# A change to a kernel

A Trainium2 kernel in raw Bass. Each change is traced through the code before it is run; then its result is given, and at the end why.

## The inputs

The reference program's inputs, by name, type and shape:

~~~text
L0_attn_x3d: float32 [2, 1024, 128]
L0_attn_nu_log: float32 [32]
L0_attn_theta_log: float32 [32]
L0_attn_B_re: float32 [32, 128]
L0_attn_B_im: float32 [32, 128]
L0_attn_C_re: float32 [128, 32]
L0_attn_C_im: float32 [128, 32]
L0_attn_D_mat: float32 [128, 128]
L0_attn_W1: float32 [128, 512]
L0_attn_W2: float32 [512, 128]
L0_attn_res_logit: float32 []
L0_ffn_Wr1: float32 [128, 32]
L0_ffn_br1: float32 [32]
L0_ffn_Wr2: float32 [32, 8]
L0_ffn_br2: float32 [8]
L0_ffn_Ws1: float32 [128, 512]
L0_ffn_bs1: float32 [512]
L0_ffn_Ws2: float32 [512, 128]
L0_ffn_bs2: float32 [128]
L0_ffn_We1: float32 [8, 128, 512]
L0_ffn_be1: float32 [8, 512]
L0_ffn_We2: float32 [8, 512, 128]
L0_ffn_be2: float32 [8, 128]
L0_c: float32 [2, 128]
L0_wmod: float32 [128, 768]
L1_attn_input_norm_w: float32 [128]
L1_attn_a_log: float32 [128]
L1_attn_c_out: float32 [128]
L1_attn_d_skip: float32 [128]
L1_attn_ff_norm_w: float32 [128]
L1_attn_ff_fc_w: float32 [256, 128]
L1_attn_ff_proj_w: float32 [128, 256]
L1_ffn_ln1_weight: float32 [128]
L1_ffn_ln1_bias: float32 [128]
L1_ffn_ln2_weight: float32 [128]
L1_ffn_ln2_bias: float32 [128]
L1_ffn_qkv_weight: float32 [192, 128]
L1_ffn_proj_weight: float32 [128, 128]
L1_ffn_router_weight: float32 [128, 8]
L1_ffn_moe_w1: float32 [8, 128, 256]
L1_ffn_moe_w2: float32 [8, 256, 128]
L1_c: float32 [2, 128]
L1_wmod: float32 [128, 768]
~~~

## The kernel

This version passes the check below. Parts that the changes do not touch are left out, as marked.

~~~python
from contextlib import ExitStack
import numpy as np
import concourse.bass as bass
from concourse import mybir
F32 = mybir.dt.float32
F32R = mybir.dt.float32r
I32 = mybir.dt.int32
U32 = mybir.dt.uint32
ALU = mybir.AluOpType
ACT = mybir.ActivationFunctionType
AX = mybir.AxisListType
P = 128
# ... lines 13 to 19 stand in the diff
    return float(high), float(value - float(high))
def adaln_two_layers(nc, A, out):
    B, L, D = A["L0_attn_x3d"].shape
    NS = A["L0_attn_B_re"].shape[0]
    HID = A["L0_attn_W1"].shape[1]
    NJ0 = HID // P
    NE = A["L0_ffn_We1"].shape[0]
# ... lines 27 to 30 left out
    T = B * L
    NT = T // P
    NC = T // CH
    CPB = NC // B
# ... lines 35 to 44 left out
    with ExitStack() as ctx:
        def sb(name, shape, dt=F32):
            return ctx.enter_context(nc.sbuf_tensor(name, shape, dt))
        def sems(names):
            return [ctx.enter_context(nc.semaphore(n)) for n in names.split()]
        X = sb("X", [P, NT, D])
        HT = sb("HT", [P, NT, D])
        Hh = sb("Hh", [P, T], F32R)
        Hl = sb("Hl", [P, T], F32R)
        ACC = sb("ACC", [P, T])
        GT = sb("GT", [P, T])
# ... lines 56 to 60 left out
        AH = sb("AH", [P, RING, CH], F32R)
        AL = sb("AL", [P, RING, CH], F32R)
        def cut(region, at, n):
            return region[:, at:at + n]
        RM = sb("RM", [P, 6144])
        A32 = cut(RM, 0, NJ0 * CH).rearrange("p (j n) -> p j n", j=NJ0)
        WB = [cut(RM, 2048 + CH * n, CH) for n in range(2)]
        MG = [cut(RM, 3072 + CH * n, CH) for n in range(2)]
        GR = cut(RM, 4096, 4 * CH).rearrange("p (g n) -> p g n", g=2)
# ... lines 70 to 93 left out
        MF = sb("MF", [P, 2, 6, B])
# ... lines 95 to 101 left out
        B1 = sb("B1", [P, 1 + NE, NJ0])
# ... lines 103 to 132 left out
        PS = ctx.enter_context(nc.psum_tensor("PS", [P, 8, CH], F32))
# ... lines 134 to 136 left out
        SA, CA, GAT, SBT, CB, GB = range(6)
# ... lines 138 to 140 left out
        gr_in = sems("gr_in0 gr_in1 gr_in2 gr_in3")
        (const, dch, pch, sc_done, modps, mod_done, modr_done, scb_done, gam_in, gam, trig_in, trig, turned, tw_done, tw2_done, modr_cp) = sems(
            "const dch pch sc_done modps mod_done modr_done scb_done gam_in gam trig_in trig turned tw_done tw2_done modr_cp")
        (a_ve, a_rs, a_xn, a_tp, a_h, a_bu, a_u, a_wc, a_ws, a_y, a_yc, a_hid0, a_hid1, a_gel0, a_gel1, a_z, a_t, a_bk, a_x) = sems(
            "a_ve a_rs a_xn a_tp a_h a_bu a_u a_wc a_ws a_y a_yc a_hid0 a_hid1 a_gel0 a_gel1 a_z a_t a_bk a_x")
        (b_ve, b_rs, b_xn, b_tp, b_h, b_hh, b_hl, b_r1, b_rl, b_lg, b_d, b_e, b_t2, b_e2, b_g, b_gt, b_gtc) = sems(
            "b_ve b_rs b_xn b_tp b_h b_hh b_hl b_r1 b_rl b_lg b_d b_e b_t2 b_e2 b_g b_gt b_gtc")
        (w_hi, w_split, m_hid, m_act, m_hi, m_hiv, m_lo, m_out, m_gated, m_wb, m_acc, m_accv) = sems(
            "w_hi w_split m_hid m_act m_hi m_hiv m_lo m_out m_gated m_wb m_acc m_accv")
        (c_be, c_t, c_bk, c_x) = sems("c_be c_t c_bk c_x")
# ... lines 151 to 162 left out
        def tk(c):
            return slice(CH * c, CH * (c + 1))
# ... lines 165 to 174 left out
        steps, blocks, experts = [], [], []
        for layer in range(2):
# ... lines 177 to 195 left out
        NU_ = len(blocks)
        def at_most(k, test):
            return sum(1 for s in steps[:k + 1] if test(s))
        def spreads(k):
            return at_most(k, lambda s: s.ex.e >= 0)
        def pool_sums(k):
            return at_most(k, lambda s: not s.first_of_sum and not s.own_vector)
        def vector_sums(k):
            return at_most(k, lambda s: s.own_vector)
        def wait_sum(eng, k):
            if steps[k].first_of_sum:
                eng.wait_ge(m_gated, k + 1)
            elif steps[k].own_vector:
                eng.wait_ge(m_accv, vector_sums(k))
            else:
                eng.wait_ge(m_acc, pool_sums(k))
        def by_vector(u):
            return u < len(blocks) and blocks[u][0].g in (0,) and u % 3 == 3 - 1
# ... lines 214 to 285 stand in the diff
            def load(dst, src, sem):
                sp.dma_start(dst, src).then_inc(sem, 16)
            with nc.allow_non_contiguous_dma(reason="small parameters"):
                for c in range(2):
                    load(X[:, tsl(c), :], x_rows[:, tsl(c), :], x_in0)
                for g in range(4):
                    load(COL[NS * g:NS * (g + 1), NU:NU + 1], column("L0_attn_nu_log"), col_in)
                    load(COL[NS * g:NS * (g + 1), TH:TH + 1], column("L0_attn_theta_log"), col_in)
                load(COL[:, AL_:AL_ + 1], column("L1_attn_a_log"), col_in)
# ... lines 295 to 324 left out
                load(TR[:, 10, :], A["L1_ffn_proj_weight"], tr2_in)
            def raw(ex):
                s = ex.q % 2
                if ex.q >= 2:
                    sp.wait_ge(w_split, ex.q - 1)
                if ex.e < 0:
                    w1, w2 = A["L0_ffn_Ws1"], A["L0_ffn_Ws2"]
                elif ex.layer == 0:
                    w1, w2 = A["L0_ffn_We1"][ex.e], A["L0_ffn_We2"][ex.e]
                else:
                    w1, w2 = A["L1_ffn_moe_w1"][ex.e], A["L1_ffn_moe_w2"][ex.e]
                load(WRAW[0][s][:, 0:ex.nj * P], w1, raw_in[s])
                load(WRAW[1][s][:, 0:ex.nj * P], w2.rearrange("(p j) n -> p (j n)", j=ex.nj), raw_in[s])
            def rows(g):
                for c in (2 * (g % 2), 2 * (g % 2) + 1):
                    sp.wait_ge(b_gtc if g < 2 else e_gtc, c + 1)
                    if g >= 1 and c % 2 == 0:
# ... lines 342 to 348 stand in the diff
                    rows(rows_after[ex.q])
            for c in range(NC):
                sp.wait_ge(f_o, c + 1)
                sp.dma_start(out_rows[:, tsl(c), :], X[:, tsl(c), :]).then_inc(out_in, 16)
            sp.wait_ge(out_in, 16 * NC)
        @block.gpsimd
        def _(pool):
            linked = [0]
            newest = [None]
            def note(ins, sem, count):
                ins.then_inc(sem, 1)
                newest[0] = (sem, count)
# ... lines 361 to 369 left out
            def root(ve, rs, c):
                pool.wait_ge(ve, c + 1)
                note(nc.gpsimd.tensor_tensor(RS[:, tsl(c)], VE[:, tsl(c)], MH[:, tsl(c)], ALU.pow), rs, c + 1)
# ... lines 373 to 380 left out
            def a_out_sin(c):
                pool.wait_ge(a_u, c + 1)
                if c >= 2:
                    pool.wait_ge(a_z, c - 1)
                note(nc.gpsimd.tensor_tensor(WS[c % 2], TS[:, tk(c % CPB)], U[c % 2], ALU.mult), a_ws, c + 1)
            def rests_of(ex):
                s, at = ex.slot, slice(ex.at, ex.at + ex.nj)
                r1 = WRAW[0][ex.q % 2][:, 0:ex.nj * P].rearrange("p (m j) -> p j m", j=ex.nj)
                r2 = WRAW[1][ex.q % 2][:, 0:ex.nj * P].rearrange("p (j m) -> p j m", j=ex.nj)
                pool.wait_ge(w_hi, 2 * ex.q + 1)
                nc.gpsimd.tensor_tensor(W1l[s][:, at, :], r1, W1h[s][:, at, :].bitcast(F32), ALU.subtract)
                pool.wait_ge(w_hi, 2 * ex.q + 2)
                note(nc.gpsimd.tensor_tensor(W2l[s][:, at, :], r2, W2h[s][:, at, :].bitcast(F32), ALU.subtract),
                     w_split, ex.q + 1)
            def spread(st):
                if st.k >= 2:
                    pool.wait_ge(m_gated, st.k - 1)
                pool.wait_ge(gr_in[st.g], 2 * 16 * (NE // 4))
                pool.wait_ge(*newest[0])
                e = st.ex.e
# ... lines 401 to 416 stand in the diff
                    pool.wait_ge(modr_done, 1)
                b = c // CPB
                link(nc.gpsimd.tensor_tensor(HT[:, tsl(c), :], XN[:, tsl(c % 2), :],
                                             MODR[:, b, scale:scale + 1, :].to_broadcast([P, TPC, D]), ALU.mult))
                note(nc.gpsimd.tensor_tensor(HT[:, tsl(c), :], HT[:, tsl(c), :],
                                             MODR[:, b, shift:shift + 1, :].to_broadcast([P, TPC, D]), ALU.add), mod, c + 1)
            def gate_input(c):
                pool.wait_ge(e_n2, c + 1)
                b = c // CPB
# ... lines 426 to 434 stand in the diff
                e_rs2=lambda c: root(e_ve2, e_rs2, c), e_rs3=lambda c: root(e_ve3, e_rs3, c))
        @block.scalar
        def _(act):
            act.wait_ge(mod_in, 64)
            nc.scalar.activation(SC[:, :, :], CT[:, :, :], ACT.Silu).then_inc(sc_done, 1)
            act.wait_ge(trig_in, 1)
# ... lines 441 to 443 left out
            def evacuate(tp, out_sem, c, dst, bank, scale, bias=0.0):
                act.wait_ge(tp, c + 1)
                nc.scalar.activation(dst, PS[:, bank, :], ACT.Identity, scale=scale, bias=bias).then_inc(out_sem, 1)
            def st_a_h(c):
# ... lines 448 to 451 left out
            def st_a_yc(c):
                act.wait_ge(a_y, c + 1)
                nc.scalar.activation(Y[c % 2], PS[:, bx(c), :], ACT.Copy).then_inc(a_yc, 1)
            def st_a_gel(c, half):
                for j in (2 * half, 2 * half + 1):
                    act.wait_ge(a_hid1 if half else a_hid0, 2 * c + j % 2 + 1)
                    nc.scalar.activation(G0[c % 2][:, j, :], PS[:, bx(c) + j % 2, :], ACT.Gelu_apprx_tanh)\
                        .then_inc(a_gel1 if half else a_gel0, 1)
            def st_b_h(c):
                b = c // CPB
                evacuate(b_tp, b_h, c, hc(c), bx(c), MF[:, 0, CB, b:b + 1], MF[:, 0, SBT, b:b + 1])
                nc.scalar.activation(Hh[:, tk(c)], PS[:, bx(c), :], ACT.Identity, scale=MF[:, 0, CB, b:b + 1],
                                     bias=MF[:, 0, SBT, b:b + 1]).then_inc(b_hh, 1)
            def st_b_rl(c):
                act.wait_ge(b_r1, c + 1)
                nc.scalar.activation(GT[0:NR, tk(c)], PS[0:NR, by(c), :], ACT.Relu, bias=BR1[:, :]).then_inc(b_rl, 1)
# ... lines 468 to 470 left out
            def st_b_e2(c):
                act.wait_ge(b_t2, c + 1)
                nc.scalar.activation(RV[:, 4, tsl(c)], RV[:, 3, tsl(c)], ACT.Tanh, scale=0.25).then_inc(b_e2, 1)
            def st_gtc(gt, gtc, c):
                act.wait_ge(gt, c + 1)
                nc.scalar.activation(GT[0:NE, tk(c)], PS[0:NE, gt_bank(gt, c), 0:CH], ACT.Copy).then_inc(gtc, 1)
            def gt_bank(gt, c):
                return by(c) if gt is b_gt else bx(c)
            def highs_of(ex):
                s, at = ex.slot, slice(ex.at, ex.at + ex.nj)
                r1 = WRAW[0][ex.q % 2][:, 0:ex.nj * P].rearrange("p (m j) -> p j m", j=ex.nj)
                r2 = WRAW[1][ex.q % 2][:, 0:ex.nj * P].rearrange("p (j m) -> p j m", j=ex.nj)
                act.wait_ge(raw_in[ex.q % 2], 32 * (ex.q // 2 + 1))
                if ex.before >= 0:
# ... lines 485 to 510 stand in the diff
                act.wait_ge(turned, 3)
                nc.scalar.activation(TW[:, T_Q0:T_Q0 + 2, :].rearrange("p a b -> p (a b)")[:, 0:QKV], PS[:, 2, 0:QKV], ACT.Copy)
                nc.scalar.activation(TW[:, T_PJ, :], PS[:, 2, QKV:QKV + P], ACT.Copy).then_inc(tw2_done, 1)
            def st_mod_cp(_):
                act.wait_ge(modps, 2)
                for b in range(B):
                    for n in range(2):
                        last = nc.scalar.activation(MODR[:, b, 3 * n:3 * n + 3, :].rearrange("p a b -> p (a b)"),
                                                    PS[:, 2 * b + n, 0:3 * D], ACT.Copy)
                last.then_inc(modr_cp, 1)
            def st_d_g(c):
                for j in range(NF):
                    act.wait_ge(d_fc, NF * c + j + 1)
                    nc.scalar.activation(G1[c % 2][:, j, :], PS[:, bx(c) + j, :], ACT.Silu).then_inc(d_g, 1)
            def st_e_l1(c):
                evacuate(e_tp, e_l1, c, hc(c), bx(c), COL[:, L1W:L1W + 1], COL[:, L1B:L1B + 1])
            def st_e_qv(c):
                for n in range(TPC // 2):
                    act.wait_ge(e_qk, (TPC // 2) * c + n + 1)
                    t = TPC * c + 2 * n
                    nc.scalar.activation(QV[:, t:t + 2, :], PS[:, by(c) - n, 0:2 * QKV].rearrange("p (t n) -> p t n", t=2),
                                         ACT.Copy).then_inc(e_qv, 1)
            def st_e_e(c):
                if c >= CPB:
                    act.wait_ge(e_dd, c - CPB + 1)
                    nc.scalar.activation(ST_[:, c % 2, :], SD[:, c % 2, :], ACT.Tanh,
                                         scale=float(0.5 / np.sqrt(np.float32(HD)))).then_inc(e_e, 1)
            def st_e_l2(c):
# ... lines 539 to 547 stand in the diff
                d_g=st_d_g, e_l1=st_e_l1, e_qv=st_e_qv, e_e=st_e_e,
                e_aot=lambda c: evacuate(e_at, e_aot, c, AOT[c % 2], by(c), 1.0),
                e_l2=st_e_l2, e_ee=lambda c: st_exp(e_d, e_ee, c), e_gtc=lambda c: st_gtc(e_gt, e_gtc, c))
        @block.tensor
        def _(pe):
            def mm(bank, lhsT, rhs, start=True, stop=True, rows=P, cols=slice(0, CH)):
                return nc.tensor.matmul(PS[0:rows, bank, cols], lhsT, rhs, start=start, stop=stop)
            def turn_tiles(bank, src, rows=P):
# ... lines 556 to 560 left out
            for n in range(2):
                for j in range(6):
                    at = (6 * n + j) * B
                    last = mm(3, WMOD[n][:, j * D:(j + 1) * D], SC[:, n, :], cols=slice(at, at + B))
            last.then_inc(modps, 1)
# ... lines 566 to 569 left out
            def st_mod_turn(_):
# ... lines 571 to 577 left out
            def st_mod_mm(_):
# ... lines 579 to 586 left out
            def st_a_tp(c):
# ... lines 588 to 591 left out
            def st_a_bu(c):
# ... lines 593 to 597 left out
            def st_a_y(c):
# ... lines 599 to 602 left out
            def st_a_hid(c, half):
                if c == 0 and half == 0:
                    pe.wait_ge(lru_in, 32)
                pe.wait_ge(a_yc, c + 1)
                for j in (2 * half, 2 * half + 1):
                    if half == 1:
                        pe.wait_ge(a_gel0, 2 * c + j % 2 + 1)
                    mm(bx(c) + j % 2, LW1[:, j * P:(j + 1) * P], Y[c % 2]).then_inc(a_hid1 if half else a_hid0, 1)
# ... lines 611 to 634 left out
            def hidden(u):
                st, j = blocks[u]
                ex, c = st.ex, st.c
                w = slice(ex.at, ex.at + ex.nj)
                if u == ex.start:
                    pe.wait_ge(w_split, ex.q + 1)
                if st.first_of_sum and j == 0:
                    pe.wait_ge(b_hl if ex.layer == 0 else e_hl, c + 1)
                if u == 0:
                    pe.wait_ge(modr_cp, 1)
                if u >= 2:
                    pe.wait_ge(m_act, u - 1)
                mm(u % 2, W1h[ex.slot][:, w, :][:, j, :], Hh[:, tk(c)], stop=False)
                mm(u % 2, W1h[ex.slot][:, w, :][:, j, :], Hl[:, tk(c)], start=False, stop=False)
                mm(u % 2, W1l[ex.slot][:, w, :][:, j, :], Hh[:, tk(c)], start=False).then_inc(m_hid, 1)
            def output(u):
                st, j = blocks[u]
                ex, bank = st.ex, 2 + st.k % 2
                a = ex.at + j
                if j == 0 and st.k >= 2:
                    pe.wait_ge(m_gated, st.k - 1)
                pe.wait_ge(m_lo, u + 1)
# ... lines 657 to 667 stand in the diff
                    pe.wait_ge(e_gtc, c - 1)
                mm(bx(c), BE2[:, :], GT[0:NE, tk(c)]).then_inc(c_be, 1)
            def st_c_bk(c):
                pe.wait_ge(c_t, c + 1)
                turn_tiles(by(c), lambda n: TE[c % 2][:, n * P:(n + 1) * P]).then_inc(c_bk, 1)
            def st_d_tp(c):
                pe.wait_ge(d_nt, c + 1)
                turn_tiles(bx(c), lambda n: HT[:, TPC * c + n, :])
                turn_tiles(by(c), lambda n: xn(c, n)).then_inc(d_tp, 1)
            def st_d_tp2(c):
                pe.wait_ge(d_x1, c + 1)
                turn_tiles(bx(c), lambda n: X1[c % 2][:, n * P:(n + 1) * P]).then_inc(d_tp2, 1)
            def st_d_tp3(c):
                pe.wait_ge(d_n2t, c + 1)
                turn_tiles(by(c), lambda n: xn(c, n)).then_inc(d_tp3, 1)
            def st_d_fc(c):
                pe.wait_ge(d_n2, c + 1)
                for j in range(NF):
                    mm(bx(c) + j, TW[:, T_F0 + j, :], N2[c % 2]).then_inc(d_fc, 1)
# ... lines 687 to 713 left out
            def st_e_tp2(c):
                pe.wait_ge(e_n2, c + 1)
                turn_tiles(by(c), lambda n: xn(c, n)).then_inc(e_tp2, 1)
            def st_e_lg(c):
# ... lines 718 to 720 left out
                last.then_inc(e_lg, 1)
            def st_e_cn(c):
                if c == 0:
                    pe.wait_ge(const, 3)
                pe.wait_ge(e_cs, c + 1)
                flat = "p t e -> p (t e)"
                mm(by(c), UT[:, :], CSO[:, tsl(c), :].rearrange(flat), stop=False, cols=slice(0, NE * TPC))
                mm(by(c), ON[:, :], CS[:, tsl(c), :].rearrange(flat), start=False, cols=slice(0, NE * TPC)).then_inc(e_cn, 1)
            def st_f_bk(c):
                pe.wait_ge(e_gtc, NC)
                wait_sum(pe, last_step[1][c])
# ... lines 732 to 738 stand in the diff
                e_lg=st_e_lg, e_cn=st_e_cn, e_gt=lambda c: st_gt(e_g, e_gt, bx(c), c), f_bk=st_f_bk)
        @block.vector
        def _(dve):
            linked = [0]
            def link(ins):
                linked[0] += 1
                ins.then_inc(dch, 1)
# ... lines 746 to 748 left out
            PI2A, rest = two_part(2.0 * np.pi)
# ... lines 750 to 786 left out
            def rows(buf, c):
                return lambda n: buf[:, TPC * c + n, :]
# ... lines 789 to 794 left out
            def st_a_ve(c):
                dve.wait_ge(x_in0 if c < 2 else x_in1, 32)
                stats(c, rows(X, c), a_ve, 1e-5)
            def st_a_xn(c):
                if c >= 2:
                    dve.wait_ge(b_tp, c - 1)
                normalise(c, xns(c), rows(X, c), a_rs, a_xn)
# ... lines 802 to 866 left out
            def upper_tables(_):
                double(CH)
                input_table(tk(1))
            def small_things(_):
# ... lines 871 to 877 left out
            def st_mod_rows(_):
# ... lines 879 to 882 left out
            def st_a_u(c):
# ... lines 884 to 892 left out
            def st_a_t(c):
# ... lines 894 to 930 left out
                return V.tensor_tensor(GA[:, t4, :], EQ1[:, t4, :], EQ2[:, t4, :], ALU.add)
            def st_b_t2(c):
                link(top_two(b_e, c))
                V.tensor_tensor(RV[:, 3, tsl(c)], M8[:, tsl(c), 1], M8[:, tsl(c), 0], ALU.subtract).then_inc(b_t2, 1)
            def st_b_g(c):
                dve.wait_ge(b_e2, c + 1)
# ... lines 937 to 977 stand in the diff
                link(V.scalar_tensor_tensor(TE[c % 2], PS[:, bx(c), :], COL[:, BS2:BS2 + 1], ACC[:, tk(c)], ALU.add, ALU.add))
                V.tensor_scalar(TE[c % 2], TE[c % 2], MF[:, 0, GB, c // CPB:c // CPB + 1], None, ALU.mult).then_inc(c_t, 1)
            def st_d_ve(c):
                dve.wait_ge(c_x, c + 1)
                stats(c, rows(X, c), d_ve, 1e-5)
            def st_d_ve2(c):
                dve.wait_ge(d_ht, c + 1)
                stats(c, rows(HT, c), d_ve2, 1e-6, rms=True)
            def st_d_x1(c):
                dve.wait_ge(d_nf, c + 1)
# ... lines 988 to 990 left out
                if c >= 1:
                    dve.wait_ge(d_x1, c)
                link(V.scalar_tensor_tensor(SK, NFM[p], COL[:, DS:DS + 1], PS[:, bx(c), :], ALU.mult, ALU.add))
                dve.wait_ge(d_hs, c + 1)
                V.scalar_tensor_tensor(X1[p], HS[p], COL[:, CO:CO + 1], SK, ALU.mult, ALU.add).then_inc(d_x1, 1)
# ... lines 996 to 1053 left out
            def st_e_cs(c):
# ... lines 1055 to 1063 left out
                last.then_inc(e_cs, 1)
# ... lines 1065 to 1069 left out
            def st_e_g(c):
                dve.wait_ge(e_cn, c + 1)
                before = PS[:, by(c), 0:NE * TPC].rearrange("p (t e) -> p t e", e=NE)
                link(V.tensor_scalar(KEEP[:, tsl(c), :], before, CAP, None, ALU.is_lt))
                V.tensor_tensor(GA[:, tsl(c), :], GA[:, tsl(c), :], KEEP[:, tsl(c), :], ALU.mult).then_inc(e_g, 1)
            def st_f_o(c):
                dve.wait_ge(f_bk, c + 1)
# ... lines 1077 to 1084 stand in the diff
                d_xn=lambda c: normalise(c, xns(c), rows(X, c), d_rs, d_xn), d_ve2=st_d_ve2,
                d_nt=lambda c: normalise(c, xns(c), rows(HT, c), d_rs2, d_nt, rms=True), d_x1=st_d_x1, d_ve3=st_d_ve3,
                d_n2t=lambda c: normalise(c, xns(c), xns(c), d_rs3, d_n2t, rms=True), d_u=st_d_u,
                d_x=lambda c: add_x(c, d_bk, d_x), e_ve=st_e_ve, e_xn=lambda c: normalise(c, xns(c), rows(X, c), e_rs, e_xn),
                e_ve2=st_e_ve2, e_n1=lambda c: normalise(c, xns(c), rows(HT, c), e_rs2, e_n1), e_dd=st_e_dd, e_ao=st_e_ao,
                e_h1=st_e_h1, e_n2=lambda c: normalise(c, xns(c), rows(HT, c), e_rs3, e_n2), e_hl=lambda c: st_hl(e_hh, e_hl, c),
                e_d=lambda c: st_logits(e_lg, e_d, c), e_cs=st_e_cs, e_g=st_e_g, f_o=st_f_o)
# ... lines 1092 to 1110 left out
~~~

## The check

Each version is built for the chip and then run in the instruction-level simulator with its race detector on. The run must end, and the outputs must be finite and agree with the reference within bounds. A version can fail by a data race, a semaphore race, a deadlock, NaN or inf, wrong values, a read of memory that it has not written, or a refusal by the build. The simulator fills memory that was never written with NaN and refuses most reads of bytes that still belong to an earlier tile.

## Change 1, to the kernel above

~~~diff
--- before.py
+++ after.py
@@ -13,7 +13,6 @@
 CH = 512
 TPC = CH // P
 RING = 6
-LAG = 4
 def two_part(value, bits=12):
     high = np.float32(value)
     high = (high.view(np.uint32) & np.uint32(0xFFFFFFFF << (24 - bits) & 0xFFFFFFFF)).view(np.float32)
@@ -214,72 +213,150 @@
         def highs(u):
             return sum(1 for n in range(u + 1) if not by_vector(n))
         last_step = [[max(s.k for s in steps if s.ex.layer == n and s.c == c) for c in range(NC)] for n in range(2)]
-        gates = {s.last + LAG: s for s in steps}
-        spreading = {s.last + LAG - 1: s for s in steps if s.ex.e >= 0}
-        sums = {s.last + LAG + 1: s for s in steps if not s.first_of_sum}
-        splitting, u = {}, -1
-        for ex in experts[2:]:
-            u = max(ex.start - 5, experts[ex.before].last + LAG + 1, u + 1)
-            assert u <= ex.start
-            splitting[u] = ex
-        COST = dict(a_ve=1.4, a_u=1.5, a_ws=1.3, a_y=2.6, a_yc=0.6, a_hid0=1.7, a_hid1=1.7, a_gel0=1.1, a_gel1=1.1, a_z=3.4, a_t=1.2,
-                    a_x=0.6, b_ve=1.4, b_h=1.3, b_hl=0.6, b_r1=0.6, b_rl=0.6, b_lg=0.5, b_d=0.5, b_e=1.7, b_t2=2.5, b_e2=0.4, b_g=0.7,
-                    b_gt=0.4, b_gtc=0.6, c_t=1.2, c_x=0.6, d_ve=1.4, d_ht=2.5, d_ve2=1.5, d_tp=2.0, d_nf=0.6, d_x1=2.0, d_x1t=0.6,
-                    d_ve3=1.5, d_n2=0.6, d_fc=1.7, d_g=1.1, d_pj=1.7, d_u=1.2, d_x=0.6, e_ve=1.4, e_mod=2.5, e_ve2=1.4, e_l1=0.7,
-                    e_qk=1.5, e_qv=0.8, e_dd=5.0, e_e=0.5, e_ao=4.0, e_aot=0.6, e_pj=1.4, e_h1=2.0, e_l2=1.3, e_hl=0.6, e_lg=0.5,
-                    e_d=0.5, e_ee=1.7, e_cs=4.5, e_cn=0.4, e_g=0.4, e_gt=0.4, e_gtc=0.6)
+        def stages(text):
+            return {n: float(t) for n, t in (pair.split(":") for pair in text.split())}
+        TIMES = {
+            "PE": stages("a_tp:0.9 a_bu:1.9 a_y:1.9 a_hid0:1.9 a_hid1:1.9 a_z:3.6 a_bk:0.9 b_tp:0.9 b_r1:1.0 b_lg:0.5 b_gt:0.5 c_be:1.0 "
+                         "c_bk:0.9 d_tp:1.8 d_tp2:0.9 d_tp3:0.9 d_fc:1.9 d_pj:1.9 d_bk:0.9 e_tp:0.9 e_qk:1.5 e_at:0.9 e_pj:1.3 e_tp2:0.9 "
+                         "e_lg:0.5 e_cn:0.5 e_gt:0.5 f_bk:0.9 mod_turn:1.0 mod_mm:2.6 hidden:0.65 output:0.65"),
+            "ACT": stages("a_h:0.8 a_yc:0.7 a_gel0:1.1 a_gel1:1.1 b_h:1.5 b_rl:0.7 b_e:0.3 b_e2:0.3 b_gtc:0.7 d_nf:0.7 d_x1t:0.7 d_n2:0.7 "
+                          "d_g:1.1 e_l1:0.8 e_qv:0.9 e_e:0.4 e_aot:0.7 e_l2:1.5 e_ee:0.3 e_gtc:0.7 mod_tw:1.1 mod_cp:1.8 "
+                          "activate:0.57 high:0.54 w_high:1.1"),
+            "DVE": stages("a_ve:1.6 a_xn:1.1 a_u:2.0 a_t:1.2 a_x:0.7 b_ve:1.6 b_xn:1.1 b_hl:0.7 b_d:0.4 b_t2:2.0 b_g:0.6 c_t:1.3 c_x:0.7 "
+                          "d_ve:1.6 d_xn:1.1 d_ve2:1.8 d_nt:1.1 d_x1:2.1 d_ve3:1.8 d_n2t:1.1 d_u:1.2 d_x:0.7 e_ve:1.6 e_xn:1.1 e_ve2:1.6 "
+                          "e_n1:1.1 e_dd:2.2 e_ao:2.2 e_h1:2.3 e_n2:1.1 e_hl:0.7 e_d:0.4 e_cs:3.5 e_g:0.3 f_o:0.7 "
+                          "upper:3.0 small:1.5 mod_rows:2.0 rest:0.62 gate:0.65 sum_v:0.62"),
+            "POOL": stages("a_rs:1.1 a_ws:1.4 b_rs:1.1 d_rs:1.1 d_ht:2.6 d_rs2:1.1 d_rs3:1.1 e_rs:1.1 e_mod:2.6 e_rs2:1.1 e_rs3:1.1 f_x:2.6 "
+                           "w_rest:2.3 spread:0.8 sum_p:1.25"),
+        }
         ROUTE0 = "b_d b_e b_t2 b_e2 b_g b_gt b_gtc".split()
         A_ORDER = ("a_ve a_rs a_xn a_tp a_h a_bu a_u a_ws a_y a_yc a_hid0 a_gel0 a_hid1 a_gel1 a_z a_t a_bk a_x "
-                   "b_ve b_rs b_xn b_tp b_h b_hl b_r1 b_rl b_lg").split()
+                   "b_ve b_rs b_xn b_tp b_h b_hl b_r1 b_rl b_lg").split() + ROUTE0
         B_ORDER = ("c_be c_t c_bk c_x "
                    "d_ve d_rs d_xn d_ht d_ve2 d_rs2 d_nt d_tp d_nf d_x1 d_tp2 d_x1t d_ve3 d_rs3 d_n2t d_tp3 d_n2 d_fc d_g d_pj d_u d_bk d_x "
                    "e_ve e_rs e_xn e_mod e_ve2 e_rs2 e_n1 e_tp e_l1 e_qk e_qv e_dd e_e e_ao e_at e_aot e_pj e_h1 e_rs3 e_n2 e_tp2 "
                    "e_l2 e_hl e_lg e_d e_ee e_cs e_cn e_g e_gt e_gtc").split()
-        when, unit_at = {}, []
-        def lay(order, c, start, slack):
-            for name in order:
-                when[name, c] = start
-                start += COST.get(name, 1.0) + slack
-            return start
-        def place(lo, hi, start, pace):
-            for u in range(lo, hi):
-                st, j = blocks[u]
-                if st.first_of_sum and j == 0:
-                    start = max(start, when["b_hl" if st.ex.layer == 0 else "e_hl", st.c] + 0.8)
-                unit_at.append(start)
-                start += pace
-            return start
-        S1, S2, S3, S4 = (min(s.ex.start for s in steps if s.g == n) for n in range(4))
-        PACE = 1.4
-        ends = [lay(A_ORDER, c, 5.0 * c, 0.2) for c in range(2)]
-        when["upper", 0], when["small", 0] = when["a_u", 0] + 0.5, when["a_u", 0] + 2.0
-        for n, name in enumerate(("split01", "mod_turn", "mod_tw", "mod_mm", "mod_cp")):
-            when[name, 0] = when["a_yc", 0] + 4.0 + 2.0 * n
-        for c in range(2):
-            ends[c] = lay(ROUTE0, c, ends[c], 0.3)
-        for c in (2, 3):
-            lay(A_ORDER + ROUTE0, c, max(ends[0] + 1.5 * (c - 2), ends[c - 2]) - 3.5, 0.3)
-        t = place(S1, S2, when["b_hl", 0] + 0.8, max(1.4, (when["b_hl", 2] - when["b_hl", 0]) / (S2 - S1)))
-        when["mod_rows", 0] = unit_at[NJ0]
-        for lo, hi, c0 in ((S2, S3, 0), (S3, S4, 2)):
-            t = place(lo, lo + LAG + 2, t, PACE)
-            for c in (c0, c0 + 1):
-                lay(B_ORDER, c, unit_at[steps[last_step[0][c]].last + LAG + 1] + 3.0, 0.3 if c0 == 0 else 0.3)
-            until = when["e_hl", 0] if c0 == 0 else when["e_g", 3]
-            t = place(lo + LAG + 2, hi, t, max(PACE, (until - t) / (hi - lo - LAG - 2)))
-        place(S4, NU_, t, PACE)
-        unit_at += [unit_at[-1] + PACE * (n + 1) for n in range(LAG + 3)]
+        engine_of = {name: eng for eng, names in TIMES.items() for name in names}
+        TABLE = dict(a_gel0="gelu", a_gel1="gelu", b_e="exp", e_ee="exp", d_g="silu")
+        needs, rank = {}, {}
+        def task(name, n, order, *before):
+            needs[name, n] = [b for b in before if b is not None] + ([(name, n - 1)] if (name, n - 1) in needs else [])
+            rank[name, n] = order
+        def sum_task(k):
+            return ("gate" if steps[k].first_of_sum else "sum_v" if steps[k].own_vector else "sum_p", k)
         for c in range(NC):
-            when["f_x", c] = max(when["e_gtc", c] + 2.0, unit_at[S3] + 4.0) if c < 2 else unit_at[S4 + LAG * (c - 1)] + 2.0
-            lay(["f_bk", "f_o"], c, unit_at[steps[last_step[1][c]].last + LAG + 1] + 3.5, 0.5)
-        def run(skew, unit, **mine):
-            order = [(unit_at[u] + skew, "unit", u) for u in range(len(unit_at))]
-            order += [(t, name, c) for (name, c), t in when.items() if name in mine]
-            for _, name, n in sorted(order, key=lambda item: item[0]):
-                if name == "unit":
-                    unit(n)
-                else:
-                    mine[name](n)
+            chain = A_ORDER[3:] if c < 2 else A_ORDER
+            for m, name in enumerate(chain):
+                task(name, c, c * 0.1 + 0, (chain[m - 1], c) if m else None)
+            if c >= 2:
+                needs["a_tp", c].append(("b_gtc", c - 2))
+                needs["a_xn", c].append(("b_tp", c - 2))
+                needs["a_u", c].append(("a_z", c - 2))
+        task("upper", 0, 1, ("a_u", 0))
+        needs["a_u", 1].append(("upper", 0))
+        task("small", 0, 1, ("upper", 0))
+        needs["a_t", 0].append(("small", 0))
+        for m, name in enumerate(("mod_turn", "mod_tw", "mod_mm", "mod_cp", "mod_rows")):
+            task(name, 0, 6, (("mod_turn", "mod_tw", "mod_mm", "mod_cp")[m - 1], 0) if m else ("a_hid1", 0))
+        needs["mod_mm", 0].append(("small", 0))
+        for c in range(NC):
+            for m, name in enumerate(B_ORDER):
+                task(name, c, c * 0.1 + 0, (B_ORDER[m - 1], c) if m else ("b_gtc", NC - 1))
+            needs["c_t", c].append(sum_task(last_step[0][c]))
+            if c >= 2:
+                needs["c_be", c].append(("e_gtc", c - 2))
+            task("f_x", c, 9, ("e_n2", c))
+            task("f_bk", c, 0, ("e_gtc", NC - 1), sum_task(last_step[1][c]), ("f_o", c - 2) if c >= 2 else None)
+            task("f_o", c, 0, ("f_bk", c), ("f_x", c))
+        needs["d_ht", 0].append(("mod_rows", 0))
+        for u, (st, j) in enumerate(blocks):
+            k = st.k
+            task("hidden", u, 4, ("activate", u - 2) if u >= 2 else ("mod_cp", 0), ("w_rest", st.ex.q),
+                 ("b_hl" if st.ex.layer == 0 else "e_hl", st.c))
+            task("activate", u, 3, ("hidden", u), ("rest", u - NJ0) if u >= NJ0 else None)
+            high = "high_v" if by_vector(u) else "high"
+            if not by_vector(u):
+                task("high", highs(u) - 1, 3.5, ("activate", u), ("output", u - RING) if u >= RING else None)
+            task("rest", u, 3, ("high", highs(u) - 1) if not by_vector(u) else ("activate", u),
+                 ("output", u - RING) if u >= RING else None)
+            task("output", u, 3, ("rest", u), ("gate", k - 2) if j == 0 and k >= 2 else None)
+        for st in steps:
+            k, prior = st.k, sum_task(st.k - 2) if st.k >= 2 else None
+            if st.ex.e >= 0:
+                task("spread", k, 1, ("gate", k - 2) if k >= 2 else None, (("b_gtc" if st.g < 2 else "e_gtc"), st.c))
+            task("gate", k, 1, ("output", st.last), ("spread", k) if st.ex.e >= 0 else None, None if st.first_of_sum else prior,
+                 ("gate", k - 1) if k >= 1 else None)
+            if not st.first_of_sum:
+                task("sum_v" if st.own_vector else "sum_p", k, 4, ("gate", k), prior)
+        for ex in experts:
+            task("w_high", ex.q, 2, ("output", experts[ex.before].last) if ex.before >= 0 else None,
+                 ("w_rest", ex.q - 2) if ex.q >= 2 else None)
+            task("w_rest", ex.q, 2, ("w_high", ex.q))
+        for name in ("spread", "sum_v", "sum_p"):
+            ks = sorted(n for m, n in needs if m == name)
+            for a, b in zip(ks, ks[1:]):
+                needs[name, b].append((name, a))
+        def took(name, n):
+            t = TIMES[engine_of[name]][name]
+            if name in ("w_high", "w_rest") and experts[n].layer == 1:
+                t = t / 2
+            if name == "rest" and by_vector(n):
+                t = t + 0.4
+            return t
+        def after(name, n, b):
+            if name == "spread" and b[0] in ("b_gtc", "e_gtc") or name == "w_high" and b[0] == "w_rest":
+                return 3.0
+            return 0.2 if engine_of[b[0]] != engine_of[name] else 0.03
+        def listed():
+            free = dict(PE=20.0, ACT=25.0, DVE=31.0, POOL=18.0)
+            order = {eng: [] for eng in TIMES}
+            users = {t: [] for t in needs}
+            open_ = {}
+            for t, before in needs.items():
+                open_[t] = len(set(before))
+                for b in set(before):
+                    users[b].append(t)
+            ready = {eng: [] for eng in TIMES}
+            for t, n in open_.items():
+                if n == 0:
+                    ready[engine_of[t[0]]].append((0.0, t))
+            table, done = None, {}
+            while any(ready.values()):
+                best = None
+                for eng, waiting in ready.items():
+                    if not waiting:
+                        continue
+                    now = max(free[eng], min(r for r, _ in waiting))
+                    def key(item):
+                        name, n = item[1]
+                        change = 0 if eng != "ACT" or table_of(name, n) in (None, table) else 0
+                        return rank[item[1]] + change, n
+                    pick = min((item for item in waiting if item[0] <= now + 0.0), key=key)
+                    at = max(now, pick[0])
+                    if best is None or at < best[0]:
+                        best = (at, eng, pick)
+                at, eng, pick = best
+                ready[eng].remove(pick)
+                name, n = t = pick[1]
+                end = at + took(name, n)
+                if eng == "ACT" and table_of(name, n) not in (None, table):
+                    table, end = table_of(name, n), end + 1.28
+                free[eng] = done[t] = end
+                order[eng].append(t)
+                for v in users[t]:
+                    open_[v] -= 1
+                    if open_[v] == 0:
+                        ready[engine_of[v[0]]].append((max(done[b] + after(*v, b) for b in set(needs[v])), v))
+            assert len(done) == len(needs)
+            return order
+        def table_of(name, n):
+            if name == "activate":
+                return "silu" if blocks[n][0].ex.layer == 0 else "gelu"
+            return TABLE.get(name)
+        ORDER = listed()
+        def run(eng, **mine):
+            for name, n in ORDER[eng]:
+                mine[name](n)
         block = ctx.enter_context(nc.Block())
         @block.sync
         def _(sp):
@@ -342,7 +419,7 @@
                         sp.wait_ge(m_wb, spreads(max(s.k for s in steps if s.g == g - 1)))
                     for h in range(NE // 4):
                         load(GR[0:P:32, h, tk(c % 2)], GT[4 * h:4 * h + 4, tk(c)], gr_in[g])
-            rows_after = {min(ex.q for ex in experts if ex.start == s) + (3 if n == 0 else 2): n for n, s in enumerate((S1, S2, S3, S4))}
+            rows_after = {min(s.ex.q for s in steps if s.g == n) + (3 if n == 0 else 2): n for n in range(4)}
             for ex in experts:
                 raw(ex)
                 if ex.q in rows_after:
@@ -401,16 +478,11 @@
                 note(nc.gpsimd.partition_broadcast(WB[st.k % 2], GR[32 * (e % 4):32 * (e % 4) + 1, e // 4, tk(st.c % 2)]),
                      m_wb, spreads(st.k))
                 pool.wait_ge(m_wb, spreads(st.k))
-            def unit(u):
-                if u in splitting:
-                    rests_of(splitting[u])
-                if u in sums and not sums[u].own_vector:
-                    st = sums[u]
-                    pool.wait_ge(m_gated, st.k + 1)
-                    wait_sum(pool, st.k - 2)
-                    note(nc.gpsimd.tensor_tensor(ACC[:, tk(st.c)], ACC[:, tk(st.c)], MG[st.k % 2], ALU.add), m_acc, pool_sums(st.k))
-                if u in spreading:
-                    spread(spreading[u])
+            def add_up(k):
+                st = steps[k]
+                pool.wait_ge(m_gated, k + 1)
+                wait_sum(pool, k - 2)
+                note(nc.gpsimd.tensor_tensor(ACC[:, tk(st.c)], ACC[:, tk(st.c)], MG[k % 2], ALU.add), m_acc, pool_sums(k))
             def modulate(xn_sem, mod, c, shift, scale):
                 pool.wait_ge(xn_sem, c + 1)
                 if c == 0:
@@ -426,9 +498,8 @@
                 link(nc.gpsimd.tensor_tensor(HT[:, tsl(c), :], HT[:, tsl(c), :],
                                              MODR[:, b, GB:GB + 1, :].to_broadcast([P, TPC, D]), ALU.mult))
                 note(nc.gpsimd.tensor_tensor(X[:, tsl(c), :], X[:, tsl(c), :], HT[:, tsl(c), :], ALU.add), f_x, c + 1)
-            run(3.4, unit, f_x=gate_input, a_rs=lambda c: root(a_ve, a_rs, c) if c >= 2 else None, a_ws=a_out_sin,
-                b_rs=lambda c: root(b_ve, b_rs, c),
-                split01=lambda _: [rests_of(experts[q]) for q in range(2)],
+            run("POOL", w_rest=lambda q: rests_of(experts[q]), spread=lambda k: spread(steps[k]), sum_p=add_up, f_x=gate_input,
+                a_rs=lambda c: root(a_ve, a_rs, c), a_ws=a_out_sin, b_rs=lambda c: root(b_ve, b_rs, c),
                 d_rs=lambda c: root(d_ve, d_rs, c), d_ht=lambda c: modulate(d_xn, d_ht, c, SA, CA),
                 d_rs2=lambda c: root(d_ve2, d_rs2, c), d_rs3=lambda c: root(d_ve3, d_rs3, c),
                 e_rs=lambda c: root(e_ve, e_rs, c), e_mod=lambda c: modulate(e_xn, e_mod, c, SBT, CB),
@@ -485,26 +556,25 @@
                     act.wait_ge(m_out, experts[ex.before].last + 1)
                 nc.scalar.activation(W1h[s][:, at, :], r1, ACT.Copy).then_inc(w_hi, 1)
                 nc.scalar.activation(W2h[s][:, at, :], r2, ACT.Copy).then_inc(w_hi, 1)
-            def unit(u):
-                if u in splitting:
-                    highs_of(splitting[u])
-                if u < NU_:
-                    st, j = blocks[u]
-                    act.wait_ge(m_hid, u + 1)
-                    if u >= NJ0:
-                        act.wait_ge(m_lo, u - NJ0 + 1)
-                    if u == 0:
-                        act.wait_ge(modps, 2)
-                    if st.ex.layer == 0:
-                        nc.scalar.activation(A32[:, u % NJ0, :], PS[:, u % 2, :], ACT.Silu,
-                                             bias=B1[:, 1 + st.ex.e, j:j + 1]).then_inc(m_act, 1)
-                    else:
-                        nc.scalar.activation(A32[:, u % NJ0, :], PS[:, u % 2, :], ACT.Gelu_apprx_tanh).then_inc(m_act, 1)
-                if 1 <= u <= NU_ and not by_vector(u - 1):
-                    act.wait_ge(m_act, u)
-                    if u - 1 >= RING:
-                        act.wait_ge(m_out, u - RING)
-                    nc.scalar.activation(AH[:, (u - 1) % RING, :], A32[:, (u - 1) % NJ0, :], ACT.Copy).then_inc(m_hi, 1)
+            def activate(u):
+                st, j = blocks[u]
+                act.wait_ge(m_hid, u + 1)
+                if u >= NJ0:
+                    act.wait_ge(m_lo, u - NJ0 + 1)
+                if u == 0:
+                    act.wait_ge(modps, 2)
+                if st.ex.layer == 0:
+                    nc.scalar.activation(A32[:, u % NJ0, :], PS[:, u % 2, :], ACT.Silu,
+                                         bias=B1[:, 1 + st.ex.e, j:j + 1]).then_inc(m_act, 1)
+                else:
+                    nc.scalar.activation(A32[:, u % NJ0, :], PS[:, u % 2, :], ACT.Gelu_apprx_tanh).then_inc(m_act, 1)
+            own = [u for u in range(len(blocks)) if not by_vector(u)]
+            def high(n):
+                u = own[n]
+                act.wait_ge(m_act, u + 1)
+                if u >= RING:
+                    act.wait_ge(m_out, u + 1 - RING)
+                nc.scalar.activation(AH[:, u % RING, :], A32[:, u % NJ0, :], ACT.Copy).then_inc(m_hi, 1)
             def st_mod_tw(_):
                 act.wait_ge(turned, 2)
                 nc.scalar.activation(TW[:, T_F0:T_F0 + 4, :].rearrange("p a b -> p (a b)"), PS[:, 1, :], ACT.Copy)
@@ -539,9 +609,9 @@
                 evacuate(e_tp2, e_l2, c, hc(c), by(c), COL[:, L2W:L2W + 1], COL[:, L2B:L2B + 1])
                 nc.scalar.activation(Hh[:, tk(c)], PS[:, by(c), :], ACT.Identity, scale=COL[:, L2W:L2W + 1],
                                      bias=COL[:, L2B:L2B + 1]).then_inc(e_hh, 1)
-            run(1.3, unit, a_h=st_a_h, a_yc=st_a_yc, a_gel0=lambda c: st_a_gel(c, 0), a_gel1=lambda c: st_a_gel(c, 1), b_h=st_b_h,
+            run("ACT", activate=activate, high=high, w_high=lambda q: highs_of(experts[q]), a_h=st_a_h, a_yc=st_a_yc, a_gel0=lambda c: st_a_gel(c, 0), a_gel1=lambda c: st_a_gel(c, 1), b_h=st_b_h,
                 b_rl=st_b_rl, b_e=lambda c: st_exp(b_d, b_e, c), b_e2=st_b_e2, b_gtc=lambda c: st_gtc(b_gt, b_gtc, c),
-                split01=lambda _: [highs_of(experts[q]) for q in range(2)], mod_tw=st_mod_tw, mod_cp=st_mod_cp,
+                mod_tw=st_mod_tw, mod_cp=st_mod_cp,
                 d_nf=lambda c: evacuate(d_tp, d_nf, c, NFM[c % 2], by(c), COL[:, INW:INW + 1]),
                 d_x1t=lambda c: evacuate(d_tp2, d_x1t, c, XN[:, tsl(c % 2), :].rearrange("p t d -> p (t d)"), bx(c), 1.0),
                 d_n2=lambda c: evacuate(d_tp3, d_n2, c, N2[c % 2], by(c), COL[:, FNW:FNW + 1]),
@@ -657,11 +727,6 @@
                 mm(bank, W2h[ex.slot][:, a, :], AH[:, u % RING, :], start=(j == 0), stop=False)
                 mm(bank, W2l[ex.slot][:, a, :], AH[:, u % RING, :], start=False, stop=False)
                 mm(bank, W2h[ex.slot][:, a, :], AL[:, u % RING, :], start=False, stop=(j == ex.nj - 1)).then_inc(m_out, 1)
-            def unit(u):
-                if u < NU_:
-                    hidden(u)
-                if LAG <= u < NU_ + LAG:
-                    output(u - LAG)
             def st_c_be(c):
                 pe.wait_ge(b_gtc, NC)
                 if c >= 2:
@@ -732,7 +797,7 @@
                 if c >= 2:
                     pe.wait_ge(f_o, c - 1)
                 turn_tiles(by(c), lambda n: ACC[:, c * CH + n * P:c * CH + (n + 1) * P]).then_inc(f_bk, 1)
-            run(0.0, unit, mod_turn=st_mod_turn, mod_mm=st_mod_mm, a_tp=st_a_tp, a_bu=st_a_bu, a_y=st_a_y, a_hid0=lambda c: st_a_hid(c, 0),
+            run("PE", hidden=hidden, output=output, mod_turn=st_mod_turn, mod_mm=st_mod_mm, a_tp=st_a_tp, a_bu=st_a_bu, a_y=st_a_y, a_hid0=lambda c: st_a_hid(c, 0),
                 a_hid1=lambda c: st_a_hid(c, 1), a_z=st_a_z, a_bk=st_a_bk, b_tp=st_b_tp, b_r1=st_b_r1, b_lg=st_b_lg,
                 b_gt=lambda c: st_gt(b_g, b_gt, by(c), c), c_be=st_c_be, c_bk=st_c_bk, d_tp=st_d_tp, d_tp2=st_d_tp2, d_tp3=st_d_tp3,
                 d_fc=st_d_fc, d_pj=st_d_pj, d_bk=st_d_bk, e_tp=st_e_tp, e_qk=st_e_qk, e_at=st_e_at, e_pj=st_e_pj, e_tp2=st_e_tp2,
@@ -937,41 +1002,40 @@
                 V.tensor_scalar(RV[:, 0, tsl(c)], RV[:, 4, tsl(c)], -0.5, 0.5, ALU.mult, ALU.add)
                 link(V.tensor_scalar(RV[:, 1, tsl(c)], RV[:, 4, tsl(c)], 0.5, 0.5, ALU.mult, ALU.add))
                 weigh(RV[:, 0, tsl(c)], RV[:, 1, tsl(c)], c).then_inc(b_g, 1)
-            def unit(u):
-                if u >= 1 and u <= NU_:
-                    r = (u - 1) % RING
-                    if by_vector(u - 1):
-                        dve.wait_ge(m_act, u)
-                        if u - 1 >= RING:
-                            dve.wait_ge(m_out, u - RING)
-                        V.tensor_copy(AH[:, r, :], A32[:, (u - 1) % NJ0, :]).then_inc(m_hiv, 1)
-                        dve.wait_ge(m_hiv, u - highs(u - 1))
-                    else:
-                        dve.wait_ge(m_hi, highs(u - 1))
-                    V.tensor_tensor(AL[:, r, :], A32[:, (u - 1) % NJ0, :], AH[:, r, :].bitcast(F32), ALU.subtract).then_inc(m_lo, 1)
-                if u in sums and sums[u].own_vector:
-                    st = sums[u]
-                    dve.wait_ge(m_gated, st.k + 1)
-                    wait_sum(dve, st.k - 2)
-                    V.tensor_tensor(ACC[:, tk(st.c)], ACC[:, tk(st.c)], MG[st.k % 2], ALU.add).then_inc(m_accv, 1)
-                if u in gates:
-                    st = gates[u]
-                    dve.wait_ge(m_out, st.last + 1)
-                    out_ps = PS[:, 2 + st.k % 2, :]
-                    if st.ex.e < 0:
-                        V.tensor_copy(ACC[:, tk(st.c)], out_ps).then_inc(m_gated, 1)
-                        return
-                    dve.wait_ge(m_wb, spreads(st.k))
-                    if st.first_of_sum:
-                        dst = ACC[:, tk(st.c)]
-                    else:
-                        dst = MG[st.k % 2]
-                        wait_sum(dve, st.k - 2)
-                    if st.ex.layer == 0:
-                        V.tensor_tensor(dst, out_ps, WB[st.k % 2], ALU.mult).then_inc(m_gated, 1)
-                    else:
-                        V.scalar_tensor_tensor(dst, out_ps, MF[:, 1, GB, st.c // CPB:st.c // CPB + 1], WB[st.k % 2],
-                                               ALU.mult, ALU.mult).then_inc(m_gated, 1)
+            def rest(u):
+                r = u % RING
+                if by_vector(u):
+                    dve.wait_ge(m_act, u + 1)
+                    if u >= RING:
+                        dve.wait_ge(m_out, u + 1 - RING)
+                    V.tensor_copy(AH[:, r, :], A32[:, u % NJ0, :]).then_inc(m_hiv, 1)
+                    dve.wait_ge(m_hiv, u + 1 - highs(u))
+                else:
+                    dve.wait_ge(m_hi, highs(u))
+                V.tensor_tensor(AL[:, r, :], A32[:, u % NJ0, :], AH[:, r, :].bitcast(F32), ALU.subtract).then_inc(m_lo, 1)
+            def add_up(k):
+                st = steps[k]
+                dve.wait_ge(m_gated, k + 1)
+                wait_sum(dve, k - 2)
+                V.tensor_tensor(ACC[:, tk(st.c)], ACC[:, tk(st.c)], MG[k % 2], ALU.add).then_inc(m_accv, 1)
+            def gate(k):
+                st = steps[k]
+                dve.wait_ge(m_out, st.last + 1)
+                out_ps = PS[:, 2 + k % 2, :]
+                if st.ex.e < 0:
+                    V.tensor_copy(ACC[:, tk(st.c)], out_ps).then_inc(m_gated, 1)
+                    return
+                dve.wait_ge(m_wb, spreads(k))
+                if st.first_of_sum:
+                    dst = ACC[:, tk(st.c)]
+                else:
+                    dst = MG[k % 2]
+                    wait_sum(dve, k - 2)
+                if st.ex.layer == 0:
+                    V.tensor_tensor(dst, out_ps, WB[k % 2], ALU.mult).then_inc(m_gated, 1)
+                else:
+                    V.scalar_tensor_tensor(dst, out_ps, MF[:, 1, GB, st.c // CPB:st.c // CPB + 1], WB[k % 2],
+                                           ALU.mult, ALU.mult).then_inc(m_gated, 1)
             def st_c_t(c):
                 dve.wait_ge(c_be, c + 1)
                 wait_sum(dve, last_step[0][c])
@@ -1077,8 +1141,8 @@
                 dve.wait_ge(f_x, c + 1)
                 x = X[:, tsl(c), :].rearrange("p t d -> p (t d)")
                 V.tensor_tensor(x, x, PS[:, by(c), :], ALU.add).then_inc(f_o, 1)
-            run(2.6, unit, upper=upper_tables, small=small_things, mod_rows=st_mod_rows, a_ve=lambda c: st_a_ve(c) if c >= 2 else None,
-                a_xn=lambda c: st_a_xn(c) if c >= 2 else None, a_u=st_a_u, a_t=st_a_t,
+            run("DVE", rest=rest, gate=gate, sum_v=add_up, upper=upper_tables, small=small_things, mod_rows=st_mod_rows, a_ve=st_a_ve,
+                a_xn=st_a_xn, a_u=st_a_u, a_t=st_a_t,
                 a_x=lambda c: add_x(c, a_bk, a_x), b_ve=st_b_ve, b_xn=lambda c: normalise(c, xns(c), rows(X, c), b_rs, b_xn),
                 b_hl=lambda c: st_hl(b_hh, b_hl, c), b_d=lambda c: st_logits(b_lg, b_d, c), b_t2=st_b_t2, b_g=st_b_g,
                 c_t=st_c_t, c_x=lambda c: add_x(c, c_bk, c_x), d_ve=st_d_ve,
~~~

### Trace

1. Hunks in diff order.
- `LAG = 4` is removed.
- `COST`, `lay`, `place` and `when` give way to `TIMES`, `needs`, `rank` and `listed()`. `run(eng, **mine)` then walks `ORDER[eng]`.
- `rows_after` is computed from `steps`.
- GpSimd: `unit` is split into `add_up` (ACC, MG, `m_acc`) plus the calls `w_rest` and `spread`.
- Scalar: `unit` becomes `activate` (A32, banks 0 and 1, `m_act`) and `high` (AH, `m_hi`). The `split01` stage is gone.
- Tensor: `unit` is removed, and `hidden` and `output` become separate stages.
- Vector: `unit` becomes `rest` (AH, AL, `m_lo`, `m_hiv`), `add_up` (`m_accv`) and `gate` (`m_gated`). The `None` wrappers on `a_ve` and `a_xn` go.
- No buffer, bank, operand shape or semaphore is new. Only program order and indices change.

2. Does the Python run? `users[b].append(t)` needs every prerequisite to be a task.
- `("a_ve", 0)` is never named, because chunks 0 and 1 use `A_ORDER[3:]`. clause removed: see text
- `high_v` is only a local string and never becomes a task.
- `table_of` is defined before `ORDER = listed()`.
- All names in `A_ORDER` and `B_ORDER` occur in `TIMES`, for example `e_at` on PE and `e_aot` on ACT.
- Every name ordered for an engine has a keyword in that engine's `run`.
- `assert len(done) == len(needs)` catches a cycle among the listed needs.

3. Do counts stay monotone? `task` adds `(name, n - 1)`, so each stage runs in order of n. `spread`, `sum_v` and `sum_p`, whose k have gaps, are chained by the `for a, b in zip(ks, ks[1:])` loop. So `m_acc` reaches `pool_sums(k)` and `m_wb` reaches `spreads(k)` at the intended instruction. Each semaphore keeps one producing engine: `m_hi` on Scalar, `m_hiv` on Vector.

4. `high` indices. Old: unit u handled u-1 with `act.wait_ge(m_act, u)` and `m_out, u - RING`. New: block u waits `m_act, u + 1` and `m_out, u + 1 - RING`, the same numbers.
- First trips: u=0 gives n=0 and u=1 gives n=1.
- In group 0, u=2 belongs to Vector (`2 % 3 == 2`), so n=2 is u=3, and `highs(3) - 1 = 2` agrees.
- u=6 waits `m_out` >= 1 before rewriting ring slot 0, and `("output", 0)` is in its needs.

5. `rest`. u=2 waits `m_act` >= 3 and writes AH. It then waits `m_hiv, u + 1 - highs(u)` = 3-2 = 1. u=5 gives 6-4 = 2. On the other branch `m_hi >= highs(u)` also carries the earlier `m_out` wait, so AL slot reuse is covered. The last block uses the same formulas.

6. A32 and banks 0 and 1. `activate(4)` waits `m_lo` >= 1 before rewriting A32 slot 0. `rest(0)` finished only after `high(0)`, so both readers are done. `hidden(2)` waits `m_act` >= 1 before bank 0 is written again. The needs list `("rest", u - NJ0)` and `("activate", u - 2)`. A collision between Tensor and Scalar on one bank is therefore excluded by semaphores, whatever the listed times.

7. Banks 2 and 3 and MG. `output` at j=0 waits `m_gated, st.k - 1`. For k=2 that is 1, after gate 0 has read bank 2. `gate(k)` waits `wait_sum(dve, k - 2)` before rewriting `MG[k % 2]`, and `prior` lists it. `add_up(k)` waits `m_gated, k + 1` and the sum at k-2, the same chunk's previous sum inside a group. `gate(k - 1)` keeps `m_gated` in order.

8. Can mod rows collide with the first expert? `mod_cp` reads banks 0 to 3. `hidden(0)` waits `modr_cp` >= 1, and its needs name `("mod_cp", 0)`. `mod_mm` depends on `small`, which precedes `a_t(0)`. `mod_rows` precedes `d_ht(0)`, matching `modr_done`. The lines inside the mod stages are partly left out.

9. Weights. `highs_of` waits `raw_in` and, where there is a predecessor, `m_out`. `rests_of` waits `w_hi` 2q+1 and 2q+2. SP's `raw(q)` waits `w_split` q-1, listed as `("w_rest", q - 2)`. With q=0 and 1 the order is high then rest, as before. The startup loads of SP are partly left out.

10. Does an SP wait create an edge that the list omits? `spread` lists only `b_gtc` or `e_gtc` of its own chunk, while `gr_in[g]` >= `2 * 16 * (NE // 4)` needs both chunks of the group. If a Pool stage of the other chunk followed the spread, Pool would block for ever. After `b_rs(1)`, the path to `b_gtc(1)` costs about 15 us, and a spread becomes ready 3.0 after `b_gtc(0)`. The chunk lag would have to exceed about 18 us. Both chunks begin together with ranks 0 and 0.1, so a lag that large looks unlikely. For layer 1 the path after `e_rs3` is about 13 plus 3, and `c_t` of the two chunks is one step apart.

11. A second unlisted edge: `raw(q+3)` of a group g>=1 stands behind `rows(g)` in SP's stream, since `rows_after` is q+2. `w_high` does not list `e_gtc`. If Scalar reaches that `w_high` before `e_gtc` of the group's second chunk, the kernel hangs.
- Group 0: `w_high(4)` follows expert 2's outputs if `before` is two back. Those need expert 1's gates, hence its spreads and `b_gtc(1)`.
- Group 1: `b_gtc(3)` is finished long before group 0's 72 or so blocks end.
- Groups 2 and 3 depend on `before`, which is set in left-out lines. If two half-size experts pack into a slot through `ex.at`, `before` lies further back and only timing protects.

12. Sizing that timing.
- Group 1 puts about 94 us of blocks plus about 32 us of chain work on Tensor. The chain to `e_gtc(1)` is about 77 us plus blocking and lag, so it probably ends first.
- Group 2 has 32 or so blocks. Vector carries about 31 us for them below about 64 us of higher-ranked chain work, so its end falls near `e_gtc(3)` and the margin is thin. The printed lines do not settle this order.

13. Final groups and reuse. `f_bk` waits `e_gtc` NC, `wait_sum` and `f_o` c-1, and all three are listed. `f_o` waits `f_bk` and `f_x`. `c_be(2)` waits `e_gtc` >= 1 and lists `("e_gtc", 0)`. Layer 1's `gate` overwrites ACC only after `hidden` waited `e_hl`, downstream of `c_t`. XN slot reuse by `a_xn(2)` waits `b_tp` >= 1 and is listed.

14. Weighing. Races are closed by waits that travel with each stage, and the visible compute-to-compute waits are mirrored in `needs`. The riskiest access is the AH/AL ring, closed by `m_out, u + 1 - RING`. The remaining risk is a hang through the SP rows edges of steps 10 to 12, possible in layer 1 but not shown. The forecast is a pass, with deadlock as the main alternative.

Verdict before the run: it passes the check (chance of passing: 66 in 100).

### Result

The version deadlocked.

~~~text
DeadlockException: Deadlock detected!
simulate(): machine quiescent with 18 timeline(s) still parked — deadlock:
  Core 0: ACT waits for PE, PE waits for PL, PL waits for SP, SP waits for ACT.
  Core 0: ACT is stuck at I-1075 (Activation, kernel.py:525): a_y (Sem140) is 2 and must be >= 3. PE I-2687 (Matmult, kernel.py:624) would add 1, but PE is stuck at it; 1 more instruction would add to it.
  Core 0: PE is stuck at I-2687 (Matmult, kernel.py:624): a_ws (Sem139) is 2 and must be >= 3. PL I-287 (TensorTensor, kernel.py:462) would add 1, but comes 4 instructions after I-282, where PL is stuck; 1 more instruction would add to it.
  Core 0: PL is stuck at I-282 (EventSemaphore, just before kernel.py:478): gr_in0 (Sem111) is 32 and must be >= 64. SP I-
~~~

## Trying a fix

Step 10 found it: `gr_in0` is 32 of 64, and Pool's blocked spread precedes `a_ws` 3, which `a_y` 3 and ACT need. The text is cut at SP, likely waiting for `b_gtc` 2. The list needs SP's edges; step 11's `w_high` slip is mended too.

~~~diff
--- before.py
+++ after.py
@@ -270,4 +270,10 @@
             task("f_o", c, 0, ("f_bk", c), ("f_x", c))
         needs["d_ht", 0].append(("mod_rows", 0))
+        rows_at = [min(s.ex.q for s in steps if s.g == n) + (3 if n == 0 else 2) for n in range(4)]
+        def rows_need(n):
+            need = [("b_gtc" if n < 2 else "e_gtc", 2 * (n % 2) + 1)]
+            if n >= 1:
+                need.append(("spread", max(s.k for s in steps if s.g == n - 1 and s.ex.e >= 0)))
+            return need
         for u, (st, j) in enumerate(blocks):
             k = st.k
@@ -284,5 +290,5 @@
             k, prior = st.k, sum_task(st.k - 2) if st.k >= 2 else None
             if st.ex.e >= 0:
-                task("spread", k, 1, ("gate", k - 2) if k >= 2 else None, (("b_gtc" if st.g < 2 else "e_gtc"), st.c))
+                task("spread", k, 1, ("gate", k - 2) if k >= 2 else None, ("w_rest", rows_at[st.g] - 2), *rows_need(st.g))
             task("gate", k, 1, ("output", st.last), ("spread", k) if st.ex.e >= 0 else None, None if st.first_of_sum else prior,
                  ("gate", k - 1) if k >= 1 else None)
@@ -291,5 +297,6 @@
         for ex in experts:
             task("w_high", ex.q, 2, ("output", experts[ex.before].last) if ex.before >= 0 else None,
-                 ("w_rest", ex.q - 2) if ex.q >= 2 else None)
+                 ("w_rest", ex.q - 2) if ex.q >= 2 else None,
+                 *[b for n in range(4) if rows_at[n] < ex.q for b in rows_need(n)])
             task("w_rest", ex.q, 2, ("w_high", ex.q))
         for name in ("spread", "sum_v", "sum_p"):
~~~

A spread is now listed after its group's second `b_gtc` or `e_gtc` and after the `w_rest` that SP's `raw` awaits, and each `w_high` after the `rows` before its load. These edges mirror waits already in the code, so an acyclic list stays acyclic unless the waits themselves deadlock. Every engine order shifts, so a wait in left-out lines that the list omits, or a race the deadlock hid, could still appear. Chance of passing: 77 in 100.

The patched version passed the check.

The run confirms that the added edges together end the hang; the patched version was not run on a chip. The patch cures the fault: its edges repeat waits that the code already makes, and the engines still follow generated orders. The `w_high` hunk and the `w_rest` edge were not tested alone, and no run shows them needed. The try's words "stays acyclic unless the waits themselves deadlock" claim too much: the list also holds orders that are no waits, such as `("gate", k - 1)`, and a cycle could run through one of them. `assert len(done) == len(needs)` guards against that, and the patched list passed it.

## Why change 1 failed

A list that fixes in-order streams has to hold or imply every wait whose awaited event needs a stage that could be listed behind it, those met through SP's stream included. Of the waits behind `gr_in0`, `spread` named only `b_gtc` of `st.c`, plus 3.0. After `b_gtc(0)`, `spread` can be ready in 3.0, but `a_ws(2)` only after about 6.6 by `TIMES` and the 0.2 hops. Pool could thus take `spread` first. In the kernel before the change the same two-chunk wait stood, but `spreading` put each spread at `s.last + LAG - 1`, one unit before its gate, likely late enough.

A chip would hang as well (not run): the code's waits are unsatisfiable, which the Trainium skill's page on debugging hangs names as a cause.

The trace in hindsight. Step 10 found the missing edge and then closed it on the wrong rival. It asked only whether "a Pool stage of the other chunk followed the spread", and demanded a lag near 18 us. It never tried chunk 2, although `needs["a_tp", c].append(("b_gtc", c - 2))` releases chunk 2 at the same `b_gtc(0)` that the first spread of chunk 0 lists. Summing `a_tp`, `a_h`, `a_bu`, `a_u`, `a_ws` and `a_y` with hops puts `a_yc(2)` only about 10 us after `b_gtc(0)`. A smaller lag of chunk 1 is enough for the hang.

"Both chunks begin together" holds for `a_tp`, but it does not bound the later lag: `needs["a_u", 1].append(("upper", 0))` holds chunk 1 back by `upper:3.0` besides `a_u(0)`.

Step 14 narrowed the danger to "possible in layer 1", while the hang is in group 0. The second fault, in step 11, is a real omission from the list; no run shows it hanging. The patched version gives `w_high` the needs of the `rows` before its load, so it lacks that omission.

To carry over. When a generated schedule fixes each engine's program order, compare every semaphore wait, including those met through a DMA queue's own ordered waits, with the scheduler's dependency list. An edge replaced by a time constant is safe only if nothing that the awaited event needs, directly or through another engine's order, can be listed behind the wait, stages of later chunks included.
